# A change to a kernel

A Trainium2 kernel in Tile for eight cores. Each change is traced through the code before it is run; then its result is given, and at the end why.

## The inputs

From the reference program:

~~~python
kernel_name = 'mk_seq_preln_d2_jaxref_r8_9781be'
~~~

The reference program's inputs, by name, type and shape, before any split over the cores:

~~~text
L0_attn_x: bfloat16 [8, 256, 128]
L0_attn_Wqa: bfloat16 [128, 64]
L0_attn_Wqb: bfloat16 [64, 128]
L0_attn_Wkva: bfloat16 [128, 32]
L0_attn_Wkvb: bfloat16 [32, 64]
L0_attn_Wout: bfloat16 [128, 128]
L0_attn_bout: bfloat16 [128]
L0_ffn_W1: bfloat16 [8, 128, 512]
L0_ffn_b1: bfloat16 [8, 512]
L0_ffn_W2: bfloat16 [8, 512, 128]
L0_ffn_b2: bfloat16 [8, 128]
L0_ffn_gate_W: bfloat16 [128, 8]
L0_ffn_shared_W: bfloat16 [128, 128]
L0_ffn_shared_b: bfloat16 [128]
L0_ffn_gamma: bfloat16 [128]
L0_ffn_beta: bfloat16 [128]
L1_attn_norm_w: bfloat16 [128]
L1_attn_Wq: bfloat16 [128, 128]
L1_attn_Wk: bfloat16 [128, 128]
L1_attn_Wv: bfloat16 [128, 128]
L1_attn_Wo: bfloat16 [128, 128]
L1_attn_Wu: bfloat16 [128, 128]
L1_ffn_gate_w: bfloat16 [128, 8]
L1_ffn_gate_b: bfloat16 [8]
L1_ffn_w1: bfloat16 [8, 128, 512]
L1_ffn_b1: bfloat16 [8, 512]
L1_ffn_w2: bfloat16 [8, 512, 128]
L1_ffn_b2: bfloat16 [8, 128]
~~~

## The kernel

This version passes the check below. Parts that the changes do not touch are left out, as marked.

~~~python
import numpy as np
import ml_dtypes
from contextlib import ExitStack
import concourse.bass as bass
import concourse.tile as tile
from concourse import mybir
F32 = mybir.dt.float32
BF = mybir.dt.bfloat16
ALU = mybir.AluOpType
AF = mybir.ActivationFunctionType
AX = mybir.AxisListType
P = 128
def input_shard_spec():
    return {"L0_attn_x": (("core_a", "core_b", "hbm"), None, None)}
def _const_bf():
    i = np.arange(P)
    maskq = np.where(i[None, :] > i[:, None], -30000.0, 0.0)
    same = (i[:, None] // 32) == (i[None, :] // 32)
    cum = (same & (i[:, None] <= i[None, :])).astype(float)
    seg = ((i[:, None] // 32) == np.arange(4)[None, :]) / 32.0
    blk = ((i[:, None] // 8) == np.arange(16)[None, :]).astype(float)
    blk = np.repeat(blk[:, :, None], 9, axis=2).reshape(P, 144)
# ... lines 23 to 31 left out
    for k, v in parts.items():
        offs[k] = (o, o + v.shape[1])
        o += v.shape[1]
    arr = np.concatenate([v for v in parts.values()], axis=1).astype(ml_dtypes.bfloat16)
    return np.ascontiguousarray(arr), offs
# ... lines 37 to 50 left out
def kernel(tc, ins, outs):
    nc = tc.nc
    V, S, G, T, SY = nc.vector, nc.scalar, nc.gpsimd, nc.tensor, nc.sync
    ET = mybir.EngineType
# ... lines 55 to 62 left out
    with tc.tile_pool(name="sb", bufs=1) as sb, tc.tile_pool(name="wk", bufs=2) as wk, es:
        made = {}
        def st(shape, dt, name):
            if name not in made:
                made[name] = sb.tile(shape, dt, name=name)
            return made[name]
        ph_ = {"stack": None, "n": 0}
        def close_phase():
            if ph_["stack"] is not None:
                ph_["stack"].close()
                ph_["stack"] = None
        def phase(**tags):
            close_phase()
            ph_["n"] += 1
            ph_["stack"] = ExitStack()
            ph_["ps"] = ph_["stack"].enter_context(
                tc.tile_pool(name=f"ps{ph_['n']}", bufs=1, space=bass.MemoryType.PSUM, reuse_waits="tile"))
            ph_["tags"] = tags
        def bank(name, tag="b", dt=F32):
            return ph_["ps"].tile([P, 512 if dt == F32 else 1024], dt, name=name, tag=tag, bufs=ph_["tags"][tag])
# ... lines 83 to 92 left out
        SY.dma_start(out=wbs[64:96, 0:64], in_=ins["L0_attn_Wkvb"][:, :])
        cf = st([P, cf_np.shape[1]], F32, "cf")
        SY.dma_start(out=cf[:], in_=cf_d[:, :])
        boutb = st([P, P], BF, "boutb")
# ... lines 97 to 108 left out
        SY.dma_start(out=rows[:, 128:136], in_=ins["L1_ffn_gate_b"][:].unsqueeze(0))
        W1, W2, B2 = [], [], []
        for l in range(2):
            W1.append(st([P, 8, 512], BF, f"w1_{l}"))
            W2.append(st([P, 8, 4, P], BF, f"w2_{l}"))
            B2.append(st([8, P], BF, f"b2_{l}"))
        cb = st([P, cb_np.shape[1]], BF, "cb")
        lw = st([P, 5, P], BF, "lw")
        nw = st([P, 1], BF, "nw")
        gb = st([P, 2, P], BF, "gb")
        def load_ffn(l, n1, n2, nb2):
            SY.dma_start(out=B2[l][:], in_=ins[nb2][:, :])
            for h in range(2):
                e = slice(4 * h, 4 * h + 4)
                SY.dma_start(out=W1[l][:, e, :], in_=ins[n1][e].rearrange("e d f -> d e f"))
                SY.dma_start(out=W2[l][:, e], in_=ins[n2][e].rearrange("e (c p) o -> p e c o", p=P))
        load_ffn(0, "L0_ffn_W1", "L0_ffn_W2", "L0_ffn_b2")
        SY.dma_start(out=cb[:], in_=cb_d[:, :])
        SY.dma_start(out=gb[:, 0, :], in_=ins["L0_ffn_gamma"][:].partition_broadcast(P))
        SY.dma_start(out=gb[:, 1, :], in_=ins["L0_ffn_beta"][:].partition_broadcast(P))
        for i, k in enumerate(["Wq", "Wk", "Wv", "Wo", "Wu"]):
            SY.dma_start(out=lw[:, i, :], in_=ins["L1_attn_" + k][:, :])
        SY.dma_start(out=nw[:], in_=ins["L1_attn_norm_w"][:].unsqueeze(1))
        f1_gate = st([P, 8], BF, "f1_gate")
        SY.dma_start(out=f1_gate[:], in_=ins["L1_ffn_gate_w"][:, :])
        sel = st([8, 8 * P], BF, "sel")
        SY.dma_start(out=sel[:], in_=sel_d[:, :])
        load_ffn(1, "L1_ffn_w1", "L1_ffn_w2", "L1_ffn_b2")
        def c_(k):
            a, b = co[k]
            return cb[:, a:b]
        onesb = st([P, P], BF, "onesb")
        G.memset(onesb[:], 1.0)
        ones = onesb[0:1, :]
        identt = st([P, P], BF, "identt")
        G.affine_select(out=identt[:], in_=onesb[:], pattern=[[-1, P]], compare_op=ALU.is_equal, fill=0.0,
                        base=0, channel_multiplier=1)
        ident = identt[:]
        keep = st([P, P], BF, "keep")
        negj = st([P, P], BF, "negj")
        V.memset(negj[:], -1.0 / P)
        epst = st([P, 2], F32, "epst")
        V.memset(epst[:, 0:1], 1e-5)
        V.memset(epst[:, 1:2], 1e-11 / (1.0 + 1e-6))
        eps5, eps11 = epst[:, 0:1], epst[:, 1:2]
        S.preload_act_table_set("natural_log_exp_and_others")
        def stats_a(x, i, name):
            mv = st([P, 2, 2], F32, name + "mv")
            b6 = wk.tile([P, 6], F32, name=f"{name}b6{i}", tag="b6", bufs=4)
            V.bn_stats(out=b6[:], in_=x[:, i, :])
            V.bn_aggr(out=mv[:, i, :], in_=b6[:])
            return mv
        def stats_pair(x, name):
            mv = st([P, 2, 2], F32, name + "mv")
            b6 = [wk.tile([P, 6], F32, name=f"{name}b6{i}", tag="b6", bufs=4) for i in range(2)]
            for i in range(2):
                V.bn_stats(out=b6[i][:], in_=x[:, i, :])
            for i in range(2):
                V.bn_aggr(out=mv[:, i, :], in_=b6[i][:])
            return mv
        def rsqrt(mv, i, name, bias=None):
            rs = st([P, 2], F32, name + "rs")
            ln_ = st([P, 2], F32, name + "ln")
            S.activation(out=ln_[:, i], in_=mv[:, i, 1], func=AF.Ln, bias=eps5 if bias is None else bias)
            S.activation(out=rs[:, i], in_=ln_[:, i], func=AF.Exp, scale=-0.5)
            return rs
        ONE = [slice(0, 1), slice(1, 2)]
        def warm(n, tag="b", d=None):
            if d is None:
                ph_["w"] = ph_.get("w", 0) + 1
                d = bank(f"warm{ph_['w']}", tag)
            for _ in range(n):
                T.matmul(d[:], lhsT=ident, rhs=W1[0][:, 0, :], start=True, stop=True, skip_group_check=True)
            return d
        def transposes(name, srcs, tag="b"):
            pt = bank(name, tag, BF)
            for k, s_ in enumerate(srcs):
                T.transpose(out=pt[:, k * P:(k + 1) * P], in_=s_, identity=ident)
            return pt
        qb = st([P, 2, 16, 32], BF, "qb")
        kb = st([P, 2, 4, 32], BF, "kb")
        wc = st([96, 352], BF, "wc")
        vau = st([P, 2, 4, 9], BF, "vau")
        V.memset(wc[:], 0.0)
        V.memset(qb[:], 0.0)
        G.memset(kb[:], 0.0)
        G.memset(kb[:, :, :, 24:25], 1.0)
        G.memset(vau[:], 1.0)
        G.affine_select(out=keep[:], in_=onesb[:], pattern=[[1, P]], compare_op=ALU.is_ge, fill=0.0,
                        base=0, channel_multiplier=-1)
        keep64 = st([P, 64], BF, "keep64")
        for h in range(2):
            G.tensor_copy(out=keep64[64 * h:64 * h + 64, :], in_=keep[64 * h:64 * h + 64, 64 * h:64 * h + 64])
        pxt = transposes("pxt", [x0[:, 0, :], x0[:, 1, :]])
        xT = st([P, 256], BF, "xT")
        mv0 = [stats_a(x0, i, "a") for i in range(2)][0]
        S.copy(out=xT[:], in_=pxt[:, 0:256])
        pw = bank("pw")
        T.matmul(pw[:, 0:96], lhsT=ident, rhs=wa[:], start=True, stop=False)
        T.matmul(pw[:, 0:96], lhsT=negj[:], rhs=wa[:], start=False, stop=True)
        wah = st([P, 96], BF, "wah")
        wal = st([P, 96], BF, "wal")
        q4 = wbs[0:64, :].rearrange("p (g j d) -> p j g d", g=4, j=4)
        qd = wc[0:64, 0:128].rearrange("p (j g d) -> p j g d", j=4, g=4)
        qsd = wc[0:64, 160:288].rearrange("p (j g d) -> p j g d", j=4, g=4)
        k4 = wbs[64:96, 0:64].rearrange("p (g d two) -> p g d two", g=4, two=2)
        ksd = wc[64:96, 288:320].rearrange("p (g d) -> p g d", g=4)
        G.tensor_copy(out=qd, in_=q4)
        G.tensor_copy(out=wc[64:96, 128:160].rearrange("p (g d) -> p g d", g=4), in_=k4[:, :, :, 0])
        G.tensor_copy(out=wc[64:96, 320:352].rearrange("p (g d) -> p g d", g=4), in_=k4[:, :, :, 1])
        V.tensor_copy(out=wah[:], in_=pw[:, 0:96])
        V.tensor_copy(out=qsd[:, :, :, 0::2], in_=q4[:, :, :, 1::2])
        V.tensor_tensor(out=wal[:], in0=pw[:, 0:96], in1=wah[:], op=ALU.subtract)
        V.tensor_copy(out=qsd[:, :, :, 1::2], in_=q4[:, :, :, 0::2])
        V.tensor_copy(out=ksd[:, :, 0::2], in_=k4[:, :, 1::2, 0])
        V.tensor_copy(out=ksd[:, :, 1::2], in_=k4[:, :, 0::2, 0])
        pqa = bank("pqa")
        T.matmul(pqa[0:96, 0:256], lhsT=wah[:], rhs=xT[:], start=True, stop=False)
        T.matmul(pqa[0:96, 0:256], lhsT=wal[:], rhs=xT[:], start=False, stop=True)
        rs0 = rsqrt(mv0, slice(0, 2), "a")
        qah = st([96, 256], BF, "qah")
        qal = st([96, 256], BF, "qal")
        V.tensor_copy(out=qah[:], in_=pqa[0:96, 0:256])
        V.tensor_tensor(out=qal[:], in0=pqa[0:96, 0:256], in1=qah[:], op=ALU.subtract)
        cst = st([P, 2, 16], F32, "cst")
        rot = st([P, 2, 2, 160], F32, "rot")
        rr = st([P, 2, 160], F32, "rr")
        pqs = []
# ... lines 237 to 243 left out
        def rope_mul(i):
            V.tensor_tensor(
                out=rot[:, i].rearrange("p c (h d) -> p c h d", d=8),
                in0=pqs[i][:, 0:320].rearrange("p (c h d) -> p c h d", c=2, d=8),
                in1=cst[:, i, :].rearrange("p (c d) -> p c d", c=2).unsqueeze(2).to_broadcast([P, 2, 20, 8]),
                op=ALU.mult)
        def rope_add(i):
            V.tensor_tensor(out=rr[:, i], in0=rot[:, i, 0, :], in1=rot[:, i, 1, :], op=ALU.add)
            rq = rr[:, i, 0:128].rearrange("p (h d) -> p h d", d=8)
            rk = rr[:, i, 128:160].rearrange("p (h d) -> p h d", d=8)
            S.copy(out=kb[:, i, :, 0:16].rearrange("p h (c d) -> p h c d", c=2),
                   in_=rk.unsqueeze(2).to_broadcast([P, 4, 2, 8]))
            S.copy(out=qb[:, i, :, 0:24].rearrange("p h (c d) -> p h c d", c=3)[:, :, 0::2, :],
                   in_=rq.unsqueeze(2).to_broadcast([P, 16, 2, 8]))
            S.activation(out=vau[:, i, :, 0:8], in_=pqs[i][:, 320:352].rearrange("p (g d) -> p g d", g=4),
                         func=AF.Copy, scale=rs0[:, i:i + 1])
            return rq, rk
        def low_terms(i, rq, rk):
            V.tensor_tensor(out=kb[:, i, :, 16:24], in0=rk, in1=kb[:, i, :, 0:8], op=ALU.subtract)
            V.tensor_tensor(out=qb[:, i, :, 8:16], in0=rq, in1=qb[:, i, :, 0:8], op=ALU.subtract)
# ... lines 264 to 271 left out
        def q_transpose(name, with_k):
            pts = [bank(f"{name}{jj}", "b", BF) for jj in range(2)]
            pkt = bank(name + "k", "b", BF) if with_k else None
            for i in range(2):
                if with_k:
                    T.transpose(out=pkt[:, i * P:(i + 1) * P], in_=kb[:, i].rearrange("p g c -> p (g c)"), identity=ident)
                for j in range(4):
                    T.transpose(out=pts[j // 2][:, (j % 2) * 256 + i * P:(j % 2) * 256 + (i + 1) * P],
                                in_=qb[:, i, 4 * j:4 * j + 4, :].rearrange("p g c -> p (g c)"), identity=ident)
            if with_k:
                V.tensor_copy(out=kT[:], in_=pkt[:, 0:256])
            for jj in range(2):
                (S.copy if jj else V.tensor_copy)(
                    out=qT[:, 2 * jj:2 * jj + 2], in_=pts[jj][:, 0:512].rearrange("p (j t) -> p j t", j=2))
        q_transpose("qTp", True)
# ... lines 287 to 291 left out
        def attn0(check):
# ... lines 293 to 297 left out
            def scores(u):
# ... lines 299 to 301 left out
                if p < 2:
                    T.matmul(s2[:], lhsT=kT[r, 0:P], rhs=qT[r, 2 * p:2 * p + 2, :].rearrange("p j t -> p (j t)"),
                             start=True, stop=True)
                else:
                    T.matmul(s2[:], lhsT=kT[r, P:256], rhs=qT[r, :, P:256], start=True, stop=True)
                pT = pTs[u] = wk.tile([P, 512], BF, name=f"pT{p}{g}", tag="pT", bufs=12)
                S.activation(out=pT[:], in_=s2[:], func=AF.Exp, scale=float(8 ** -0.5))
                if p < 2:
                    v_ = pT[:].rearrange("p (j i t) -> p j i t", j=2, i=2)[:, :, 0, :]
                else:
                    v_ = pT[:].rearrange("p (j t) -> p j t", j=4)
                masks[u] = (v_, 2 if p < 2 else 4)
            def mask(u):
                v_, n = masks[u]
                kp = keep[:].unsqueeze(1).to_broadcast([P, n, P])
                if check:
                    V.tensor_tensor(out=v_, in0=v_, in1=kp, op=ALU.mult)
                else:
                    V.scalar_tensor_tensor(out=v_, in0=v_, scalar=1e30, in1=kp, op0=ALU.min, op1=ALU.mult)
            def values(u):
                p, g = u
                pT = pTs[u]
                first = u == (0, 0)
                for jj in range(2 if p < 2 else 4):
                    h = 4 * g + jj + (2 * p if p < 2 else 0)
                    if p < 2:
                        b = 2 * jj * P
                        T.matmul(o_ps[0][:, h, :], lhsT=pT[:, b:b + P], rhs=vau[:, 0, g, :],
                                 start=first and jj == 0, stop=True, skip_group_check=True)
                        T.matmul(o_ps[1][:, h, :], lhsT=pT[:, b + P:b + 256], rhs=vau[:, 0, g, :],
                                 start=first and jj == 0, stop=False, skip_group_check=True)
                    else:
                        T.matmul(o_ps[1][:, h, :], lhsT=pT[:, jj * P:(jj + 1) * P], rhs=vau[:, 1, g, :],
                                 start=False, stop=True, skip_group_check=True)
            rsum = st([P, 2, 16], F32, "rsum")
            ob = st([P, 2, P], BF, "ob")
# ... lines 338 to 340 left out
            def finish(i):
                V.tensor_tensor(out=ob[:, i, :].rearrange("p (h d) -> p h d", d=8), in0=o_ps[i][:, :, 0:8],
                                in1=rsum[:, i, :].unsqueeze(2).to_broadcast([P, 16, 8]), op=ALU.mult)
            def turn(i):
                pt = transposes(f"pot{i}", [ob[:, i, :]], "s")
                (V.tensor_copy if i else S.copy)(out=oT[:, i, :], in_=pt[:, 0:P])
            def project(i):
                px[i] = bank(f"px{i}", "s")
                T.matmul(px[i][:, 0:P], lhsT=oT[:, i, :], rhs=wout[:], start=True, stop=True)
            def residual(i):
                V.tensor_tensor(out=x1[:, i, :], in0=px[i][:, 0:P], in1=xp[:, i, :], op=ALU.add)
            U = units
# ... lines 353 to 375 left out
        def sums_ok():
            rsum = made["rsum"]
            ok = st([P, 2, 32], F32, "ok")
            rs_ = rsum[:].rearrange("p i h -> p (i h)")
            V.tensor_scalar(out=ok[:, 0], in0=rs_, scalar1=1e-30, scalar2=None, op0=ALU.is_gt)
            V.scalar_tensor_tensor(out=ok[:, 1], in0=rs_, scalar=1e30, in1=ok[:, 0], op0=ALU.is_lt, op1=ALU.mult)
            okb = st([P, 1], BF, "okb")
            V.tensor_reduce(out=okb[:], in_=ok[:, 1], axis=AX.X, op=ALU.min)
            return okb
        def count_ok(okb):
            pf = bank("pfl", "m")
            T.matmul(pf[0:1, 0:1], lhsT=okb[:], rhs=onesb[:, 0:1], start=True, stop=True)
            return pf
        def row_max():
# ... lines 390 to 392 left out
            for kind, (qi, ki) in enumerate([(0, 0), (1, 1), (1, 0)]):
                for g in range(4):
# ... lines 395 to 397 left out
                    if kind < 2:
                        T.matmul(o, lhsT=ident, rhs=maskb, start=True, stop=False, skip_group_check=True)
                    for j in range(4):
                        T.matmul(o[:, j, :], lhsT=qT[r, j, qi * P:(qi + 1) * P], rhs=kT[r, ki * P:(ki + 1) * P],
                                 start=(kind == 2), stop=True, skip_group_check=True)
                    V.tensor_reduce(out=mx[:, kind, g, :], in_=o, axis=AX.X, op=ALU.max)
            qb4 = qb[:].rearrange("p i (j g) c -> p i g j c", g=4)
# ... lines 405 to 409 left out
        def ffn_front(l, x, gate_w, mv, residual, fill, after_gate):
# ... lines 411 to 415 left out
            rs = st([P, 2], F32, f"f{l}rs")
            def evict(dst, pt, i):
                if l == 0:
                    V.tensor_copy(out=dst[:, i * P:(i + 1) * P], in_=pt[:, 0:P])
                else:
                    V.tensor_copy(out=dst[:].rearrange("p (q m) -> p q m", q=2)[:, :, 64 * i:64 * i + 64],
                                  in_=pt[:, 0:P].rearrange("p (m q) -> p q m", q=2))
            def norm(i):
                V.tensor_scalar(out=hh[:, i, :], in0=x[:, i, :], scalar1=mv[:, i, 0:1], scalar2=rs[:, i:i + 1],
                                op0=ALU.subtract, op1=ALU.mult)
            def norm_low(E, i):
                E.tensor_scalar(out=hf[:, i, :], in0=x[:, i, :], scalar1=mv[:, i, 0:1], scalar2=rs[:, i:i + 1],
                                op0=ALU.subtract, op1=ALU.mult)
                E.tensor_tensor(out=hl[:, i, :], in0=hf[:, i, :], in1=hh[:, i, :], op=ALU.subtract)
            rsqrt(mv, ONE[0], f"f{l}")
            if l == 0:
                residual(1)
            phase(y=2, h=5, m=1)
            stats_a(x, 1, f"f{l}")
            if l == 0:
                warm(4, "h")
                norm(0)
                pt = transposes(f"ph{l}0", [hh[:, 0, :]], "y")
                norm_low(G, 0)
            rsqrt(mv, ONE[1], f"f{l}")
            if l == 0:
                S.preload_act_table_set("gelu_and_others")
            if l == 1:
                warm(5, "h")
                norm(0)
                pt = transposes(f"ph{l}0", [hh[:, 0, :]], "y")
                norm_low(G, 0)
            norm(1)
            evict(hT, pt, 0)
            fill()
            evict(hT, transposes(f"ph{l}1", [hh[:, 1, :]], "y"), 1)
            pt = transposes(f"pl{l}0", [hl[:, 0, :]], "y")
            norm_low(V, 1)
            evict(hlT, pt, 0)
            early = [ffn_w1(l, hT, 0)]
            evict(hlT, transposes(f"pl{l}1", [hl[:, 1, :]], "y"), 1)
            top = st([P, 2, 8], F32, f"top{l}")
            lgs = st([P, 2, 8], F32, f"lgs{l}")
            def gate():
                pg = bank(f"pg{l}", "m")
                lg = pg[:, 0:16].rearrange("p (i e) -> p i e", i=2)
                for i in range(2):
                    c = slice(i * P, (i + 1) * P)
                    T.matmul(lg[:, i], lhsT=hT[:, c], rhs=gate_w[:], start=True, stop=False)
                    if l == 1:
                        T.matmul(lg[:, i], lhsT=ones, rhs=rows[:, 128:136], start=False, stop=False)
                    T.matmul(lg[:, i], lhsT=hlT[:, c], rhs=gate_w[:], start=False, stop=True)
                V.tensor_copy(out=lgs[:], in_=lg)
                for i in range(2):
                    V.max(out=top[:, i, :], in_=lgs[:, i])
            def after():
                after_gate(lgs, top)
            early.append(ffn_w1(l, hT, 1, after, gate))
            return hT, lgs, top, early
        def ffn_w1(l, hT, e, mid=None, between=None):
            hs = [wk.tile([P, 2, 256], BF, name=f"hE{l}{e}{a}", tag="hE", bufs=8) for a in range(2)]
            pHs = [None, None]
            def mm(a):
                pHs[a] = bank(f"pH{l}{e}{a}", "h")
                for k in range(2):
                    c = 2 * a + k
                    T.matmul(pHs[a][:, k * 256:(k + 1) * 256], lhsT=W1[l][:, e, c * P:(c + 1) * P], rhs=hT[:], start=True, stop=True)
            def act(a):
                for k in range(2):
                    b = b1T[:, l, 4 * e + 2 * a + k:4 * e + 2 * a + k + 1]
                    o = pHs[a][:, k * 256:(k + 1) * 256]
                    if l == 0 or a == 0 or e % 2 == 0:
                        S.activation(out=hs[a][:, k, :], in_=o, func=AF.Gelu if l == 0 else AF.Relu, bias=b)
                    else:
                        V.tensor_scalar(out=hs[a][:, k, :], in0=o, scalar1=b, scalar2=0.0, op0=ALU.add, op1=ALU.max)
            mm(0)
            if between is not None:
                between()
            mm(1)
            act(0)
            if mid is not None:
                mid()
            act(1)
            return hs
        def ffn_w2(l, e, hs, comb, acc, dst):
            py = [bank(f"py{l}{e}{i}", "y" if e < 5 else "h") for i in range(2)]
            runs = [(0, 3), (1, 3), (0, 4), (1, 4)] if e == 7 else [(0, 4), (1, 4)]
            done = [0, 0]
            for i, n in runs:
                for c in range(done[i], n):
                    T.matmul(py[i][:, 0:P], lhsT=hs[c // 2][:, c % 2, i * P:(i + 1) * P], rhs=W2[l][:, e, c, :],
                             start=(c == 0), stop=(c == 3))
                done[i] = n
            for i in range(2):
                V.scalar_tensor_tensor(out=dst[:, i, :], in0=py[i][:, 0:P], scalar=comb[:, i, e:e + 1],
                                       in1=acc[:, i, :], op0=ALU.mult, op1=ALU.add)
        def ffn_experts(l, hT, early, comb, first, acc, dst, hooks):
            hs = list(early)
            for e in range(8):
                for h in hooks.get(("v", e), ()):
                    h()
                ffn_w2(l, e, hs[e], comb, first if e == 0 else acc, dst if e == 7 else acc)
                for h in hooks.get(("p", e), ()):
                    h()
                if len(hs) < 8:
                    hs.append(ffn_w1(l, hT, len(hs)))
        def b2_hooks(l, comb, acc):
            cbf = st([P, 2, 8], BF, f"cbf{l}")
            cT = st([8, 256], BF, f"cT{l}")
            t = {}
            def a():
                V.tensor_copy(out=cbf[:], in_=comb[:])
            def b():
                t["p"] = bank(f"pct{l}", "m", BF)
                for i in range(2):
                    T.transpose(out=t["p"][0:8, i * P:(i + 1) * P], in_=cbf[:, i, :], identity=ident)
            def c():
                V.tensor_copy(out=cT[:], in_=t["p"][0:8, 0:256])
            def d():
                t["b"] = bank(f"pb{l}", "m")
                for i in range(2):
                    T.matmul(t["b"][:, i * P:(i + 1) * P], lhsT=cT[:, i * P:(i + 1) * P], rhs=B2[l][:], start=True, stop=True)
            def f():
                V.tensor_tensor(out=acc[:], in0=acc[:], in1=t["b"][:, 0:256].rearrange("p (i d) -> p i d", i=2), op=ALU.add)
            return {("v", 0): [a], ("p", 1): [b], ("v", 2): [c], ("p", 2): [d], ("v", 3): [f]}
        def ffn0(mv, residual, first):
            def fill():
                if first:
                    pb1 = bank("pb1", "h", BF)
                    for l in range(2):
                        T.transpose(out=pb1[:, l * 32:(l + 1) * 32], in_=b1s[:, l, :], identity=ident[0:32, 0:32])
                    V.tensor_copy(out=b1T[:].rearrange("p l c -> p (l c)"), in_=pb1[:, 0:64])
            dl = st([P, 2], F32, "dl")
            th = st([P, 2], F32, "th")
            w2m = st([P, 2], F32, "w2m")
            comb = st([P, 2, 8], F32, "comb0")
            m1 = st([P, 2, 8], F32, "m1")
            m2 = st([P, 2, 8], F32, "m2")
            def after_gate(lg, top):
                V.tensor_tensor(out=dl[:], in0=top[:, :, 0], in1=top[:, :, 1], op=ALU.subtract)
                S.activation(out=th[:], in_=dl[:], func=AF.Tanh, scale=0.5)
                for i in range(2):
                    V.tensor_scalar(out=m2[:, i], in0=lg[:, i], scalar1=top[:, i, 1:2], scalar2=None, op0=ALU.is_ge)
                V.tensor_scalar(out=w2m[:], in0=th[:], scalar1=-0.5, scalar2=0.5, op0=ALU.mult, op1=ALU.add)
                for i in range(2):
                    V.tensor_scalar(out=m1[:, i], in0=lg[:, i], scalar1=top[:, i, 0:1], scalar2=th[:, i:i + 1],
                                    op0=ALU.is_ge, op1=ALU.mult)
                for i in range(2):
                    V.scalar_tensor_tensor(out=comb[:, i], in0=m1[:, i], scalar=w2m[:, i:i + 1], in1=m2[:, i],
                                           op0=ALU.add, op1=ALU.mult)
            hT, lg, top, early = ffn_front(0, x1, f0_gate, mv, residual, fill, after_gate)
            psh = bank("psh", "m")
            for i in range(2):
                T.matmul(psh[:, i * P:(i + 1) * P], lhsT=hT[:, i * P:(i + 1) * P], rhs=f0_sw[:], start=True, stop=False)
                T.matmul(psh[:, i * P:(i + 1) * P], lhsT=ones, rhs=rows[:, 0:128], start=False, stop=True)
            sh = st([P, 2, P], F32, "sh")
            shh = st([P, 2, P], F32, "shh")
            S.activation(out=sh[:].rearrange("p i d -> p (i d)"), in_=psh[:, 0:256], func=AF.Gelu)
            V.tensor_scalar(out=shh[:], in0=sh[:], scalar1=0.5, scalar2=None, op0=ALU.mult)
            early.append(ffn_w1(0, hT, 2))
            acc = st([P, 2, P], F32, "acc0")
            x1b = st([P, 2, P], F32, "x1b")
            for i in range(2):
                G.tensor_tensor(out=x1b[:, i], in0=x1[:, i], in1=gb[:, 1, :], op=ALU.add)
            hooks = b2_hooks(0, comb, acc)
            if first:
                t = {}
                def sums():
                    t["ok"] = sums_ok()
                def count():
                    t["pf"] = count_ok(t["ok"])
                def store():
                    V.tensor_copy(out=flag[:], in_=t["pf"][0:1, 0:1])
                def lw_t():
                    t["lw"] = transposes("plw", [lw[:, k, :] for k in range(5)], "m")
                def lw_out():
                    V.tensor_copy(out=lwT[:].rearrange("p k d -> p (k d)"), in_=t["lw"][:, 0:640])
                    V.tensor_scalar(out=nwf[:], in0=nw[:], scalar1=(1.0 + 1e-6) ** -0.5, scalar2=None, op0=ALU.mult)
                for k, f in [(("v", 2), sums), (("p", 3), count), (("v", 4), store), (("p", 4), lw_t), (("v", 5), lw_out)]:
                    hooks.setdefault(k, []).append(f)
            ffn_experts(0, hT, early, comb, shh, acc, acc, hooks)
            warm(8, "h")
            S.preload_act_table_set("natural_log_exp_and_others")
            x2 = st([P, 2, P], F32, "x2")
            mv = stats_pair(acc, "o")
            for i in range(2):
                rs = rsqrt(mv, ONE[i], "o")
            def scaled(i):
                V.scalar_tensor_tensor(out=x2[:, i], in0=acc[:, i], scalar=mv[:, i, 0:1], in1=gb[:, 0, :],
                                       op0=ALU.subtract, op1=ALU.mult)
            def added(i):
                V.scalar_tensor_tensor(out=x2[:, i], in0=x2[:, i], scalar=rs[:, i:i + 1], in1=x1b[:, i],
                                       op0=ALU.mult, op1=ALU.add)
            return x2, scaled, added
        lwT = st([P, 5, P], BF, "lwT")
        nwf = st([P, 1], F32, "nwf")
        def attn1(x2, scaled, added):
            phase(a=4, b=3, l=1)
            z = st([P, 2, P], F32, "z")
            zb = st([P, 2, P], BF, "zb")
            xn = st([P, 2, P], BF, "xn")
            zT = st([P, 2, P], BF, "zT")
            xnT = st([P, 2, P], BF, "xnT")
            va2 = st([P, 2, 16, 9], BF, "va2")
            G.memset(va2[:], 1.0)
            scaled(0)
            scaled(1)
            added(0)
            added(1)
            mv = stats_pair(x2, "c")
            for i in range(2):
                rx = rsqrt(mv, ONE[i], "cx", eps11)
            rz = rsqrt(mv, slice(0, 2), "c")
            pts = []
            for i in range(2):
                V.tensor_scalar(out=xn[:, i], in0=x2[:, i], scalar1=mv[:, i, 0:1], scalar2=rx[:, i:i + 1],
                                op0=ALU.subtract, op1=ALU.mult)
                pts.append(transposes(f"pxn{i}", [xn[:, i]], "b"))
                if i == 0:
                    wt = warm(1, "a")
            for i in range(2):
                V.tensor_scalar(out=xnT[:, i], in0=pts[i][:, 0:P], scalar1=nwf[:, 0:1], scalar2=None, op0=ALU.mult)
            for i in range(2):
                V.tensor_scalar(out=zb[:, i], in0=x2[:, i], scalar1=mv[:, i, 0:1], scalar2=rz[:, i:i + 1],
                                op0=ALU.subtract, op1=ALU.mult)
                G.tensor_scalar(out=z[:, i], in0=x2[:, i], scalar1=mv[:, i, 0:1], scalar2=rz[:, i:i + 1],
                                op0=ALU.subtract, op1=ALU.mult)
            pqk = st([P, 2, 256], BF, "pqk")
            pps, exs, rls = [], [], []
            for i in range(2):
                pp = bank(f"pp{i}", "a")
                pps.append(pp)
                T.matmul(pp[:, 0:384], lhsT=xnT[:, i], rhs=lwT[:, 0:3].rearrange("p k d -> p (k d)"), start=True, stop=True)
                exs.append(wk.tile([P, 256], F32, name=f"ex{i}", tag="ex"))
                rls.append(wk.tile([P, 256], F32, name=f"rl{i}", tag="rl"))
                S.activation(out=exs[i][:], in_=pp[:, 0:256], func=AF.Exp)
                S.activation(out=rls[i][:], in_=pp[:, 0:256], func=AF.Relu)
            for i in range(2):
                S.copy(out=va2[:, i, :, 0:8], in_=pps[i][:, 256:384].rearrange("p (h d) -> p h d", d=8))
            pzt = transposes("pzt", [zb[:, 0], zb[:, 1]], "b")
            pm = bank("pm", "l")
            for i in range(2):
                T.matmul(pm[:, 4 * i:4 * i + 4], lhsT=zb[:, i], rhs=c_("seg"), start=True, stop=True)
                T.matmul(pm[:, 128 + i * P:128 + (i + 1) * P], lhsT=c_("cum"), rhs=zb[:, i], start=True, stop=True)
            S.copy(out=zT[:].rearrange("p i t -> p (i t)"), in_=pzt[:, 0:256])
            mst = st([P, 8], BF, "mst")
            def feature(i):
                V.scalar_tensor_tensor(out=pqk[:, i], in0=exs[i][:], scalar=1.0, in1=rls[i][:], op0=ALU.min, op1=ALU.add)
            qTf = st([P, 2, P], BF, "qTf")
            kTf = st([P, 2, P], BF, "kTf")
            qm = st([P, 2, 4, P], BF, "qm")
            hmv = c_("hm").rearrange("p (j t) -> p j t", j=4)
            vflat = [va2[:, i].rearrange("p h d -> p (h d)") for i in range(2)]
            sbr = st([P, 7, 144], BF, "sbr")
            sbk = st([P, 7, 144], BF, "sbk")
            def states(q):
                pst = bank(f"pst{q}", "b")
                nn = 3 if q < 2 else 1
                for n in range(3 * q, 3 * q + nn):
                    o = pst[:, (n % 3) * 144:(n % 3) * 144 + 144]
                    if n < 4:
                        m = 32 * (n + 1)
                        T.matmul(o, lhsT=pqk[0:m, 0, 128:256], rhs=vflat[0][0:m], start=True, stop=True)
                    else:
                        m = 32 * (n - 3)
                        T.matmul(o, lhsT=pqk[:, 0, 128:256], rhs=vflat[0], start=True, stop=False)
                        T.matmul(o, lhsT=pqk[0:m, 1, 128:256], rhs=vflat[1][0:m], start=False, stop=True)
                S.copy(out=sbr[:, 3 * q:3 * q + nn, :].rearrange("p n c -> p (n c)"), in_=pst[:, 0:nn * 144])
            def states_out(E, q):
                nn = 3 if q < 2 else 1
                E.tensor_tensor(out=sbk[:, 3 * q:3 * q + nn, :], in0=sbr[:, 3 * q:3 * q + nn, :],
                                in1=c_("blk").unsqueeze(1).to_broadcast([P, nn, 144]), op=ALU.mult)
            aT = [wk.tile([P, 2, 4, 64], BF, name=f"aT{g}", tag="aT", bufs=4) for g in range(4)]
            pas = {}
            def lin_scores():
                for g in range(4):
                    pas[g] = bank(f"pa{g}", "a")
                for i in range(2):
                    for h in range(2):
                        t = slice(64 * h, 64 * h + 64)
                        for g in range(4):
                            r = slice(32 * g, 32 * g + 32)
                            T.matmul(pas[g][t, i * 256:i * 256 + 256].rearrange("p (j t) -> p j t", j=4),
                                     lhsT=kTf[r, i, t], rhs=qm[r, i, :, t], start=True, stop=True,
                                     skip_group_check=True)
            k64 = keep64[:].unsqueeze(1).to_broadcast([P, 8, 64])
            def lin_evict(g):
                S.copy(out=aT[g][:].rearrange("p i j t -> p (i j) t"), in_=pas[g][:].rearrange("p (x t) -> p x t", t=64))
            def lin_mask(E, g, direct):
                dst = aT[g][:].rearrange("p i j t -> p (i j) t")
                src = pas[g][:].rearrange("p (x t) -> p x t", t=64) if direct else dst
                E.tensor_tensor(out=dst, in0=src, in1=k64, op=ALU.mult)
            feature(0)
            ptq, ptk = [None, None], [None, None]
            def q_mask(i):
                V.tensor_tensor(out=qm[:, i], in0=ptq[i][:, 0:P].unsqueeze(1).to_broadcast([P, 4, P]), in1=hmv, op=ALU.mult)
            def k_out(i):
                S.copy(out=kTf[:, i], in_=ptk[i][:, 0:P])
            pu = bank("pu", "a")
            def qk_pair(i, between=None):
                ptq[i] = transposes(f"ptq{i}", [pqk[:, i, 0:P]], "b")
                if between is not None:
                    between()
                ptk[i] = transposes(f"ptk{i}", [pqk[:, i, P:256]], "b")
            def u_rows():
                for i in range(2):
                    T.matmul(pu[:, i * P:(i + 1) * P], lhsT=zT[:, i], rhs=lwT[:, 4], start=True, stop=True)
                T.matmul(pu[:, 256:264], lhsT=lw[:, 4, :], rhs=mst[:], start=True, stop=True)
# ... lines 724 to 728 left out
            qk_pair(1, u_rows)
            warm(1, d=wt)
            k_out(1)
            q_mask(1)
# ... lines 733 to 742 left out
            L = st([P, 2, 9], F32, "L")
# ... lines 744 to 761 left out
            states(1)
            warm(4, "l")
            V.tensor_reduce(out=lm[:], in_=L[:], axis=AX.X, op=ALU.add)
            rec = st([P, 2], F32, "rec")
# ... lines 766 to 772 left out
            for i in range(2):
                T.transpose(out=pgt[0:8, i * P:(i + 1) * P], in_=gbf[:, i, :], identity=ident)
            gT = st([8, 256], BF, "gT")
            V.tensor_copy(out=gT[:], in_=pgt[0:8, 0:256])
# ... lines 777 to 787 left out
            def lin_values(i, groups):
                if pn[i] is None:
                    pn[i] = bank(f"pn{i}", "b")
                num = pn[i][:, 0:144]
                for c in [4 * g + j for g in groups for j in range(4)]:
                    for h in range(2):
                        t = slice(64 * h, 64 * h + 64)
                        T.matmul(num[t, 9 * c:9 * c + 9], lhsT=aT[c // 4][t, i, c % 4, :], rhs=va2[t, i, c, :],
                                 start=(c == 0), stop=False, skip_group_check=True)
                for h in range(2) if groups[-1] == 2 else ():
                    t = slice(64 * h, 64 * h + 64)
                    inter = 2 * (2 * i + h) - 1
                    if inter > 0:
                        T.matmul(num[t, :], lhsT=qTf[:, i, t], rhs=sbk[:, inter, :], start=False, stop=True,
                                 skip_group_check=True)
            def lin_den(i):
                nv = pn[i][:, 0:144].rearrange("p (h d) -> p h d", d=9)
                V.tensor_scalar(out=den[:, i], in0=nv[:, :, 8], scalar1=1e-6, scalar2=None, op0=ALU.add)
                V.reciprocal(out=den[:, i], in_=den[:, i])
            def lin_out(i):
                nv = pn[i][:, 0:144].rearrange("p (h d) -> p h d", d=9)
                V.tensor_tensor(out=ao[:, i].rearrange("p (h d) -> p h d", d=8), in0=nv[:, :, 0:8],
                                in1=den[:, i].unsqueeze(2).to_broadcast([P, 16, 8]), op=ALU.mult)
            def ao_out(i):
                pt = transposes(f"pat{i}", [ao[:, i]], "b")
                S.copy(out=aoT[:, i], in_=pt[:, 0:P])
# ... lines 814 to 817 left out
            def gate_rows(i, a, b):
                pG = bank(f"pG{a}", "a")
                for k in range(a, b):
                    n = order[k][1]
                    T.matmul(pG[:, (k - a) * P:(k - a + 1) * P], lhsT=sel[:, n * P:(n + 1) * P],
                             rhs=gT[:, i * P:(i + 1) * P], start=True, stop=True)
                S.copy(out=pgs[:, a:b, :].rearrange("p n t -> p (n t)"), in_=pG[:, 0:(b - a) * P])
                return i, a, b
            def gated(i, a, b):
                V.tensor_tensor(out=pg_sb[:, a:b, :], in0=pgs[:, a:b, :],
                                in1=qTf[:, i].unsqueeze(1).to_broadcast([P, b - a, P]), op=ALU.mult)
            r0_ = gate_rows(0, 0, 3)
            lin_values(0, (2,))
            r1_ = gate_rows(1, 3, 7)
            states(2)
            lin_values(1, (0, 3, 1, 2))
            r2_ = gate_rows(1, 7, 10)
            lin_den(0)
            gated(*r0_)
            lin_out(0)
            states_out(V, 2)
            gated(*r1_)
            lin_den(1)
            gated(*r2_)
            lin_out(1)
            x3 = st([P, 2, P], F32, "x3")
            t3 = st([P, 2, P], F32, "t3")
            pxr = [None, None]
            pxa = [None, None]
            def project(i, a, b):
                pxr[i] = bank(f"pxr{i}", "a")
                for k in range(a, b):
                    n = order[k][1]
                    T.matmul(pxr[i][:, 0:P], lhsT=pg_sb[:, k, :],
                             rhs=sbk[:, n, :].rearrange("p (h d) -> p h d", d=9)[:, :, 0:8], start=(k == a), stop=(k == b - 1))
            def attend(i):
                pxa[i] = bank(f"pxa{i}", "a")
                T.matmul(pxa[i][:, 0:P], lhsT=aoT[:, i], rhs=lwT[:, 3], start=True, stop=True)
            def residual(i):
                V.scalar_tensor_tensor(out=x3[:, i], in0=pxa[i][:, 0:P], scalar=gcur[:, i:i + 1], in1=t3[:, i],
                                       op0=ALU.mult, op1=ALU.add)
            project(0, 0, 3)
            ao_out(0)
            project(1, 3, 10)
            ao_out(1)
            attend(0)
            attend(1)
            for i in range(2):
                V.tensor_tensor(out=t3[:, i], in0=pxr[i][:, 0:P], in1=xg[:, i], op=ALU.add)
            residual(0)
            residual(1)
            mv3 = stats_a(x3, 0, "f1")
            return x3, mv3, residual
        mine = st([P, 2, P], BF, "mine")
        def ffn1(x3, mv, residual):
            x3b = st([P, 2, P], BF, "x3b")
            acc = st([P, 2, P], F32, "acc1")
            x3p = st([P, 2, P], F32, "x3p")
            mask = st([P, 2, 8], F32, "mask1")
            def after_gate(lg, top):
                for i in range(2):
                    V.tensor_scalar(out=mask[:, i], in0=lg[:, i], scalar1=top[:, i, 1:2], scalar2=None, op0=ALU.is_ge)
            def fill():
                G.tensor_copy(out=x3b[:], in_=x3[:])
                warm(1, "h")
            hT, lg, top, early = ffn_front(1, x3, f1_gate, mv, residual, fill, after_gate)
            perm = c_("perm").rearrange("p (a q m) -> p a q m", a=2, q=2)
            pb = bank("pperm", "m")
            for q in range(2):
                for a in range(2):
                    T.matmul(pb[:, q * P:(q + 1) * P], lhsT=perm[:, a, q, :], rhs=x3b[:, a, :], start=(a == 0), stop=(a == 1))
            S.copy(out=x3p[:], in_=pb[:, 0:256].rearrange("p (i d) -> p i d", i=2))
            early.append(ffn_w1(1, hT, 2))
            ffn_experts(1, hT, early, mask, x3p, acc, mine, b2_hooks(1, mask, acc))
        mvr = attn0(True)
        ffn1(*attn1(*ffn0(*mvr, True)))
        close_phase()
        rv = nc.values_load(flag[0:1, 0:1], min_val=0, max_val=P)
        with tc.If(rv < P):
            row_max()
            ffn1(*attn1(*ffn0(*attn0(False), False)))
            close_phase()
        every = st([P, 8, 256], BF, "every")
        with tc.collective(replica_groups=[list(range(8))], shared_outs=[every[:]], sems=1) as cc:
            (recv,) = cc.sems
            inc = cc.remote_dma_broadcast_einops(every[:], mine[:].rearrange("p i d -> p (i d)"), remote_sem=recv,
                                                 repeat="R p f -> S p R f")
            cc.wait_inc(recv, inc, acquire=[every[:]])
        SY.dma_start(out=out.rearrange("b (p q) d -> p b (q d)", q=2), in_=every[:])
~~~

## The check

Each version is built for the chip and then run in the instruction-level simulator with its race detector on. The run must end, and the outputs must be finite and agree with the reference within bounds. A version can fail by a data race, a semaphore race, a deadlock, NaN or inf, wrong values, a read of memory that it has not written, or a refusal by the build. The simulator fills memory that was never written with NaN and refuses most reads of bytes that still belong to an earlier tile. Tile gives a tile its slot at its first write; tiles of one tag take their slots in the order in which the code first writes them, while other ready work may be reordered; a deadlock over slots is found when the kernel is built.

## Change 1, to the kernel above

~~~diff
--- before.py
+++ after.py
@@ -173,12 +173,13 @@
             S.activation(out=rs[:, i], in_=ln_[:, i], func=AF.Exp, scale=-0.5)
             return rs
         ONE = [slice(0, 1), slice(1, 2)]
-        def warm(n, tag="b", d=None):
+        def warm(n, tag="b", d=None, after=None):
             if d is None:
                 ph_["w"] = ph_.get("w", 0) + 1
                 d = bank(f"warm{ph_['w']}", tag)
+            w = ident if after is None else after
             for _ in range(n):
-                T.matmul(d[:], lhsT=ident, rhs=W1[0][:, 0, :], start=True, stop=True, skip_group_check=True)
+                T.matmul(d[0:w.shape[-1], :], lhsT=w, rhs=W1[0][:, 0, :], start=True, stop=True, skip_group_check=True)
             return d
         def transposes(name, srcs, tag="b"):
             pt = bank(name, tag, BF)
@@ -484,7 +485,7 @@
                 for k in range(2):
                     b = b1T[:, l, 4 * e + 2 * a + k:4 * e + 2 * a + k + 1]
                     o = pHs[a][:, k * 256:(k + 1) * 256]
-                    if l == 0 or a == 0 or e % 2 == 0:
+                    if l == 0 or a == 0 or e not in (1, 3, 5):
                         S.activation(out=hs[a][:, k, :], in_=o, func=AF.Gelu if l == 0 else AF.Relu, bias=b)
                     else:
                         V.tensor_scalar(out=hs[a][:, k, :], in0=o, scalar1=b, scalar2=0.0, op0=ALU.add, op1=ALU.max)
@@ -498,16 +499,20 @@
             act(1)
             return hs
         def ffn_w2(l, e, hs, comb, acc, dst):
-            py = [bank(f"py{l}{e}{i}", "y" if e < 5 else "h") for i in range(2)]
+            if e < 6:
+                yb = bank(f"py{l}{e}", "y")
+                py = [yb[:, i * P:(i + 1) * P] for i in range(2)]
+            else:
+                py = [bank(f"py{l}{e}{i}", "h")[:, 0:P] for i in range(2)]
             runs = [(0, 3), (1, 3), (0, 4), (1, 4)] if e == 7 else [(0, 4), (1, 4)]
             done = [0, 0]
             for i, n in runs:
                 for c in range(done[i], n):
-                    T.matmul(py[i][:, 0:P], lhsT=hs[c // 2][:, c % 2, i * P:(i + 1) * P], rhs=W2[l][:, e, c, :],
+                    T.matmul(py[i], lhsT=hs[c // 2][:, c % 2, i * P:(i + 1) * P], rhs=W2[l][:, e, c, :],
                              start=(c == 0), stop=(c == 3))
                 done[i] = n
             for i in range(2):
-                V.scalar_tensor_tensor(out=dst[:, i, :], in0=py[i][:, 0:P], scalar=comb[:, i, e:e + 1],
+                V.scalar_tensor_tensor(out=dst[:, i, :], in0=py[i], scalar=comb[:, i, e:e + 1],
                                        in1=acc[:, i, :], op0=ALU.mult, op1=ALU.add)
         def ffn_experts(l, hT, early, comb, first, acc, dst, hooks):
             hs = list(early)
@@ -594,7 +599,7 @@
                 for k, f in [(("v", 2), sums), (("p", 3), count), (("v", 4), store), (("p", 4), lw_t), (("v", 5), lw_out)]:
                     hooks.setdefault(k, []).append(f)
             ffn_experts(0, hT, early, comb, shh, acc, acc, hooks)
-            warm(8, "h")
+            warm(3, "h")
             S.preload_act_table_set("natural_log_exp_and_others")
             x2 = st([P, 2, P], F32, "x2")
             mv = stats_pair(acc, "o")
@@ -620,6 +625,10 @@
             G.memset(va2[:], 1.0)
             scaled(0)
             scaled(1)
+            wt = bank("warmA", "a")
+            late = st([P, 2], BF, "late")
+            G.tensor_copy(out=late[:], in_=made["ors"][:])
+            warm(6, d=wt, after=late[:])
             added(0)
             added(1)
             mv = stats_pair(x2, "c")
@@ -632,7 +641,7 @@
                                 op0=ALU.subtract, op1=ALU.mult)
                 pts.append(transposes(f"pxn{i}", [xn[:, i]], "b"))
                 if i == 0:
-                    wt = warm(1, "a")
+                    warm(1, d=wt)
             for i in range(2):
                 V.tensor_scalar(out=xnT[:, i], in0=pts[i][:, 0:P], scalar1=nwf[:, 0:1], scalar2=None, op0=ALU.mult)
             for i in range(2):
@@ -657,6 +666,7 @@
             for i in range(2):
                 T.matmul(pm[:, 4 * i:4 * i + 4], lhsT=zb[:, i], rhs=c_("seg"), start=True, stop=True)
                 T.matmul(pm[:, 128 + i * P:128 + (i + 1) * P], lhsT=c_("cum"), rhs=zb[:, i], start=True, stop=True)
+            warm(1, d=wt)
             S.copy(out=zT[:].rearrange("p i t -> p (i t)"), in_=pzt[:, 0:256])
             mst = st([P, 8], BF, "mst")
             def feature(i):
@@ -879,7 +889,6 @@
                     V.tensor_scalar(out=mask[:, i], in0=lg[:, i], scalar1=top[:, i, 1:2], scalar2=None, op0=ALU.is_ge)
             def fill():
                 G.tensor_copy(out=x3b[:], in_=x3[:])
-                warm(1, "h")
             hT, lg, top, early = ffn_front(1, x3, f1_gate, mv, residual, fill, after_gate)
             perm = c_("perm").rearrange("p (a q m) -> p a q m", a=2, q=2)
             pb = bank("pperm", "m")
~~~

### Trace

1. The diff, in order.
 - `warm` gains `after`; the stationary operand becomes `w`, the output `d[0:w.shape[-1], :]`.
 - `act(a)` in `ffn_w1`: for l=1, a=1, expert 7 moves from `V.tensor_scalar` to `S.activation`.
 - `ffn_w2`: for e<6 one "y" bank holds both halves; e=6 and 7 take two "h" banks each. `py[i]` is now an access pattern 128 columns wide.
 - `warm(8, "h")` becomes `warm(3, "h")`.
 - `attn1`: `wt` is allocated earlier as "warmA" in tag "a"; new SBUF tile `late` [P, 2] BF; copy on GpSimd from `made["ors"]`; six matmuls into `wt`.
 - The later `wt = warm(1, "a")` becomes `warm(1, d=wt)`; another `warm(1, d=wt)` follows the `pm` matmuls.
 - `fill` in `ffn1` loses `warm(1, "h")`.

2. `warm` with the default operand: `ident` is `identt[:]`, shape [128, 128], so `d[0:128, :]` is the whole bank, the same as the old `d[:]`. With `late[:]`, shape [128, 2], the output is `d[0:2, :]`, two partitions by 512 fp32. Contraction is 128 on both sides, both operands are BF, and the output is 2 KiB, one bank. The Trainium skill limits a matmul output to one bank, and this meets it exactly. The start partition is 0, so the column tile position is legal.

3. Does a name fail at `made["ors"]`? In `ffn0`, `rs = rsqrt(mv, ONE[i], "o")` calls `st([P, 2], F32, name + "rs")`, so the key is "ors". `attn1` is called with the result of `ffn0`, so the key exists. Columns: i=0 writes `rs[:, 0:1]`, i=1 writes `rs[:, 1:2]`; the copy reads both, and both are traced earlier. No unwritten byte is read. The values are Exp of -0.5 times Ln of a variance plus 1e-5, hence finite.

4. `G.tensor_copy(out=late[:], in_=made["ors"][:])` converts F32 to BF, SBUF to SBUF; GpSimd touches no PSUM. The matmul is the only reader of `late`. In the `tc.If` branch the same `late` is written again; Tile orders that write after the earlier matmul reads, since both go through tracked tiles. Its GpSimd neighbours are the `va2` memset before and the `z` tensor_scalar after. The copy waits on ScalarE for `ors`, which depends on `acc` and on no later GpSimd instruction, so no cycle forms there.

5. Is a partial write of `wt` dangerous? Quadrant 0 receives two partitions, then `warm(1, d=wt)` writes all 128 with `start=True`. No printed line reads `wt`, so neither stale data nor the bits matter. All these writes come from TensorE, in queue order.

6. Slots of tag "a" (bufs=4). Old first-write order: warm tile, pp0, pp1, pu, then the pa banks. New order: warmA, pp0, pp1, pu, pa0..pa3. It is the same sequence; only the first one starts sooner. One of the four pa banks needs the slot of `wt`, whose last printed use is still `warm(1, d=wt)` after `qk_pair(1, u_rows)`. The added call after `pm` lies before that. That added matmul reads `ident` and `W1[0]`, both ready long before, and `pm` belongs to tag "l". Lines 724 to 728 and 733 to 742 are left out, but the lifetime end of `wt` does not move on the printed lines. The slot order cannot close a circle here.

7. Could the first write of warmA wait on the former phase in a circle? The last of the former pool's banks are released by VectorE reads of py7 and by TensorE `warm(3, "h")`. Both precede in code, and neither needs anything from `attn1`. warmA additionally waits on `late`, which follows the last `ffn0` statistics. The transposes of `pxn0` come after it and need `mv` of `x2`, which needs no PE result of the new phase. This is forward-only.

8. `ffn_w2`, e=0: `yb = bank("pyl0", "y")`, `py[0]` = columns 0:128, `py[1]` = 128:256. Runs are [(0, 4), (1, 4)]. Matmuls: i=0, c=0 start, c=1, 2, c=3 stop; then i=1, c=0 start, through c=3. The second start clears the bits of the whole bank over all four quadrants. Group 0 has had its last add by then, and only bits are cleared, so its data stays. The middle trip e=3 is the same. At e=5 the bank is still shared, with the same runs.

9. Interleaved runs [(0, 3), (1, 3), (0, 4), (1, 4)] hold only for e == 7. There a shared bank would lose group 0's first three terms at group 1's start. But e == 7 takes the `else` branch, two separate "h" banks. That suspicion fails on the condition `e < 6`.

10. Could scheduling pull group 1's c=0 (needs only `hs[0]`) ahead of group 0's c=2 (needs `hs[1]`)? That would make c=2 overwrite a partial sum, with wrong values. The two write one tile in one bank. Tile gives two TensorE instructions on a same-bank pair queue order, so the program order in the queue is kept: c=3 of group 0 precedes the start of group 1. MATMULs then complete in program order, as the Trainium skill states for TensorE. This is the sharpest risk, and the queue order removes it.

11. The VectorE reads: `scalar_tensor_tensor` for i=0 reads columns 0:128 after both groups in code. Tile tracks a bank-level dependency across engines, so the read waits for the i=1 matmuls too; PE does not write the bank meanwhile. One PSUM input, `acc` and `comb` in SBUF: legal.

12. Tag "y", bufs=2: ph0, ph1, pl0, pl1, py0, ..., py5, each one bank. py0 reuses pl0's slot, freed by `evict(hlT, pt, 0)`; py2 reuses py0's, freed by the STT of e=0; py5 reuses py3's. Each release depends only on earlier code. Tag "h", bufs=5: after the last pH (expert 7, issued in trip e=4) come py6 twice, py7 twice, then the warm tile for l=0. py6 needs pH slots freed by `act`, whose hE tiles (8 slots, four experts) are freed by w2 of earlier experts. Expert 7's hE slots are expert 3's, consumed at e=3. No circular wait.

13. Removing `warm(1, "h")` takes out one "h" tile and no wait that anyone needed; `ffn_front`'s own `warm(5, "h")` remains. Fewer matmuls in `warm(3, "h")` change only timing. The counter for warm names still advances uniquely.

14. Relu with bias for e=7, a=1 on ScalarE computes the same max(x+b, 0); `b1T` already feeds that engine for a=0. `late` costs a few bytes per partition, so a space sum is not needed.

15. No fault remains. The riskiest new access is the second accumulation group's `start` in the shared `yb` bank; it is closed by the sequential `runs` for e<6 together with the TensorE queue order on one bank. The forecast is that the version passes.

Verdict before the run: it passes the check (chance of passing: 90 in 100).

### Result

The version passed the check.

## Why change 1 passed

A near version produced NaN or inf:

~~~text
concourse.bass_interp.WorkerFailure: Worker process crashed during simulation: 1 (exit code 1), 4 (exit code 1), 5 (exit code 1), 6 (exit code 1), 7 (exit code 1), 8 (exit code 1)
Worker 1 raised bass_rust.NonfiniteError: the PE array's copy of I-742's weights has 1 nan elements, 0.1953125%
(The other workers' errors are in this exception's `raised`, and on stderr.)
~~~

From that version to this one:

~~~diff
--- before.py
+++ after.py
@@ -178,5 +178,5 @@
                 ph_["w"] = ph_.get("w", 0) + 1
                 d = bank(f"warm{ph_['w']}", tag)
-            w = ident if after is None else after.bitcast(BF)
+            w = ident if after is None else after
             for _ in range(n):
                 T.matmul(d[0:w.shape[-1], :], lhsT=w, rhs=W1[0][:, 0, :], start=True, stop=True, skip_group_check=True)
@@ -627,5 +627,7 @@
             scaled(1)
             wt = bank("warmA", "a")
-            warm(6, d=wt, after=made["ors"][:])
+            late = st([P, 2], BF, "late")
+            G.tensor_copy(out=late[:], in_=made["ors"][:])
+            warm(6, d=wt, after=late[:])
             added(0)
             added(1)
~~~

The change could most easily have broken at the stationary operand that `warm` now takes through `after`. `made["ors"]` is F32, [P, 2], while the moving operand `W1[0][:, 0, :]` is BF. This version converts by value: `G.tensor_copy(out=late[:], in_=made["ors"][:])`, and `late` is BF. A finite reciprocal root stays finite after that conversion, so the weights hold two ordinary numbers per partition.

The near version passed `made["ors"][:]` and took `after.bitcast(BF)`. A bitcast relabels bytes: each 4-byte float becomes two 2-byte patterns, and the half made of low mantissa bits can be any pattern, a NaN among them. The message fits: "the PE array's copy of I-742's weights has 1 nan elements, 0.1953125%". One element in 512 is that percentage, and 128 partitions times 2 floats times 2 halves is 512. The message names no tile, but the two versions differ only in these lines and this one passed, so I-742 is one of these warm matmuls. No printed line reads `wt`, so the simulator objected to the weights themselves, not to an output. The rule comes from the message.

The other sharp place is the shared "y" bank: for `e < 6` the runs are `[(0, 4), (1, 4)]`, so the second `start` comes after the first group's last add.

On a chip. No chip run of this version is shown, and a pass in the simulator leaves that open.

The trace in hindsight. The forecast was right. Steps 2 to 4 decided it: `late` is BF, written from `ors`, finite. Steps 8 to 10 closed the bank sharing.

Step 6 is right that the first writes of tag "a" keep their sequence; `wt` also gains six matmuls plus one after `pm`, and none of them moves its last printed use. Its account of the last `wt` use rests partly on left-out lines.

Step 11's "PE does not write the bank meanwhile" rests on Tile's same-bank serialisation, which holds. Steps 7 and 12 argued no slot circle; the build and the pass settle that for this build. Step 4 called the conversion F32 to BF without asking what skipping it would do, which the near run shows.

To carry over. When a float32 tile is handed to a bf16 matmul as an operand, check whether the line converts the values or only bitcasts the bytes, even if nothing reads the product: the simulator checks the weights for NaN.
